# A change to a kernel

A Trainium2 kernel in raw Bass. Each change is traced through the code before it is run; then its result is given, and at the end why.

## The kernel

This version passes the check below.

~~~python
from contextlib import ExitStack
import concourse.bass as bass
from concourse import mybir
ALU = mybir.AluOpType
ACT = mybir.ActivationFunctionType
AX_X = mybir.AxisListType.X
F32 = mybir.dt.float32
BF16 = mybir.dt.bfloat16
EPS = 1e-5
SCORE_SCALE = 1.0 / 64 ** 0.5
def audio_tower(nc, x, tok_pack, emb_pack, weights, rows, out):
    NB, C, T = x.shape
    D = out.shape[2]
    H = T // 2
    NP = NB // 2
    DV = D + 1
    BIG = float(4 * T)
    x_pairs = x.rearrange("(k h) c t -> k (h c) t", h=2)
    out_pairs = out.rearrange("(j b) (a p) d -> j p (b a) d", b=2, p=H)
    with ExitStack() as ctx:
        def sb(name, shape, dt=F32):
            return ctx.enter_context(nc.sbuf_tensor(name, shape, dt))
        def sem(name):
            return ctx.enter_context(nc.semaphore(name))
        def bank(name):
            return ctx.enter_context(nc.psum_tensor(name, [128, 512], F32))
        bank_x = [bank("bank_x0"), bank("bank_x1")]
        bank_np, bank_v, bank_s0, bank_s1, bank_at, bank_o = (
            bank("bank_" + n) for n in ("np", "v", "s0", "s1", "at", "o"))
        x_ps = [t[0:H, 0:2 * D].rearrange("p (a d) -> p a d", a=2) for t in bank_x]
        n1t_ps = bank_np[:, 0:T]
        p_ps = bank_np[:, 0:T]
        v_ps = bank_v[0:H, 0:2 * D].rearrange("p (a d) -> p a d", a=2)
        s_ps = [t[0:H, 0:2 * T].rearrange("p (a t) -> p a t", a=2) for t in (bank_s0, bank_s1)]
        at_ps = bank_at[0:H, 0:2 * T].rearrange("p (c s) -> p c s", c=2)
        o_ps = bank_o[0:H, 0:2 * (D + 2)].rearrange("p (a d) -> p a d", a=2)
        sums_ps = bank_o[0:H, 260:260 + T]
        t2_ps = [t[:, 0:2 * T] for t in bank_x]
        f1_ps = [bank_s0[:, 0:2 * T], bank_v[:, 0:2 * T]]
        y_ps = [t[0:H, :].rearrange("p (n d) -> p n d", d=D) for t in (bank_np, bank_at)]
        tok_w = sb("tok_w", [128, D + 4])
        lin_t = tok_w[:, 0:D]
        conv_b = tok_w[:, D + 3:D + 4]
        lin_c = sb("lin_c", [128, D])
        lin_mean = sb("lin_mean", [128, 1])
        emb_b = sb("emb_b", [C + 1, D])
        emb_mean = sb("emb_mean", [C + 1, 1])
        emb_c = sb("emb_c", [C + 1, D])
        mean_w = sb("mean_w", [C + 1, H])
        cb = sb("cb", [C + 1, D])
        cb_rest = sb("cb_rest", [C + 1, D])
        cb_rest2 = sb("cb_rest2", [C + 1, D])
        cb_hi = sb("cb_hi", [C + 1, D], BF16)
        cb_mid = sb("cb_mid", [C + 1, D], BF16)
        cb_rows = sb("cb_rows", [C + 1, D], BF16)
        warm = sb("warm", [128, 64], BF16)
        ones_b = sb("ones_b", [C + 1, H], BF16)
        w_sb = sb("w_sb", [128, 5 * D + 1])
        wq_t, wk_t, w_v, w1_t, w2_t = (w_sb[:, n * D:(n + 1) * D] for n in range(5))
        b1_col = w_sb[:, 5 * D:5 * D + 1]
        qk_w = sb("qk_w", [128, D])
        rows_sb = sb("rows_sb", [H, 3 * D])
        gamma = rows_sb[:, 0:D]
        beta_4, b2_4 = (rows_sb[:, n * D:(n + 1) * D].unsqueeze(1).broadcast_to((H, 4, D)) for n in (1, 2))
        ones_f = sb("ones_f", [H, H])
        ident = sb("ident", [128, 128])
        neg_half = sb("neg_half", [H, 4])
        eps = sb("eps", [H, 4])
        neg_one = sb("neg_one", [H, 4])
        one = sb("one", [H, 4])
        token_row = sb("token_row", [H, T])
        token_col = sb("token_col", [H, 2])
        x_head = sb("x_head", [128, 4, T + 2])
        x_slot = sb("x_slot", [128, T + 2])
        tap0 = sb("tap0", [128, T])
        tap01 = sb("tap01", [128, T])
        xc = sb("xc", [128, T])
        squared = sb("squared", [H, 4, D])
        var_x = sb("var_x", [H, 4])
        var_x_eps = sb("var_x_eps", [H, 4])
        rstd_x = sb("rstd_x", [H, 4])
        scaled = sb("scaled", [H, 4, D])
        h_all = sb("h_all", [H, NB, 2 * D])
        h_pairs = h_all[:, :, :].rearrange("p (k b) d -> p k (b d)", b=2)
        h_tiles = h_all[:, :, :].rearrange("p (k b) (a d) -> p k (b a) d", b=2, a=2)
        hb_all = sb("hb_all", [H, NP, 4, D])
        bn1 = sb("bn1", [H, 4, 6])
        mv1 = sb("mv1", [H, 4, 2])
        var1_eps = sb("var1_eps", [H, 4])
        neg_mean1 = sb("neg_mean1", [H, 4])
        rstd1 = sb("rstd1", [H, 4])
        shift1 = sb("shift1", [H, 4])
        n1 = [sb(f"n1_{p}", [H, 2, D]) for p in range(2)]
        n1t = [sb(f"n1t{p}", [128, T]) for p in range(2)]
        pt = [sb(f"pt{p}", [128, T]) for p in range(2)]
        v_sb = [sb(f"v{p}", [H, 2, DV]) for p in range(2)]
        neg_max = [sb(f"neg_max{p}", [H, 2]) for p in range(2)]
        a_sb = [sb(f"a{p}", [H, 2, T]) for p in range(2)]
        at_sb = [sb(f"at{p}", [H, 2, T]) for p in range(2)]
        row_sum = sb("row_sum", [H, 2])
        sum_diag = sb("sum_diag", [H, T])
        least = sb("least", [H, 1])
        cand0 = sb("cand0", [H, T])
        cand = sb("cand", [H, T])
        c0 = sb("c0", [H, 1])
        keep = sb("keep", [H, 2])
        rinv = sb("rinv", [H, 2])
        rinv_keep = sb("rinv_keep", [H, 2])
        bn2 = sb("bn2", [H, 4, 6])
        mv2 = sb("mv2", [H, 4, 2])
        var2_eps = sb("var2_eps", [H, 4])
        mean2 = sb("mean2", [H, NP, 4])
        rstd2 = sb("rstd2", [H, NP, 4])
        n2 = [sb(f"n2_{p}", [H, 4, D]) for p in range(2)]
        n2t = [sb(f"n2t{p}", [128, 2 * T]) for p in range(2)]
        g_sb = [sb(f"g{p}", [128, 2 * T]) for p in range(2)]
        landed_head = [sem(f"landed_x{k}") for k in range(4)]
        landed_x, landed_tok, landed_emb, landed_w, landed_rows, out_done = (
            sem(n) for n in ("landed_x", "landed_tok", "landed_emb", "landed_w", "landed_rows", "out_done"))
        pads_zeroed, roots_consts, ident_zeroed, ident_ready, ones_ready, v_ones, iota_ready, tri_ready = (
            sem(n) for n in ("pads_zeroed", "roots_consts", "ident_zeroed", "ident_ready", "ones_ready",
                             "v_ones", "iota_ready", "tri_ready"))
        mean_w_ready, lin_centred, emb_centred, cb_mm, cb_ready, setup_step, qk_mm, qk_ready = (
            sem(n) for n in ("mean_w_ready", "lin_centred", "emb_centred", "cb_mm", "cb_ready", "setup_step",
                             "qk_mm", "qk_ready"))
        means_step, warm_ready = sem("means_step"), sem("warm_ready")
        tap0_ready, tap01_ready, conv_ready = (
            sem(n) for n in ("tap0_ready", "tap01_ready", "conv_ready"))
        xvar_ready, xvar_eps_ready, rstd_x_ready, x_scaled, h_ready = (
            sem(n) for n in ("xvar_ready", "xvar_eps_ready",
                             "rstd_x_ready", "x_scaled", "h_ready"))
        bn1_ready, stats1, eps1_ready, negm1_ready, rstd1_ready, shift1_ready, hb_ready = (
            sem(n) for n in ("bn1_ready", "stats1", "eps1_ready", "negm1_ready", "rstd1_ready",
                             "shift1_ready", "hb_ready"))
        stats2, eps2_ready, mean2_ready, rstd2_ready = (
            sem(n) for n in ("stats2", "eps2_ready", "mean2_ready", "rstd2_ready"))
        n2_ready, t2_mm, n2t_ready, f1_mm, gelu_ready, y_mm, y_ready = (
            sem(n) for n in ("n2_ready", "t2_mm", "n2t_ready", "f1_mm", "gelu_ready", "y_mm", "y_ready"))
        x_mm, n1_ready, n1t_mm, n1t_ready, p_mm, p_ready, v_mm, v_ready = (
            sem(n) for n in ("x_mm", "n1_ready", "n1t_mm", "n1t_ready", "p_mm", "p_ready", "v_mm", "v_ready"))
        s_mm, max_ready, exp_ready, at_mm, at_ready, o_mm, rinv_ready, keep_applied, resid_ready, bn2_ready = (
            sem(n) for n in ("s_mm", "max_ready", "exp_ready", "at_mm", "at_ready", "o_mm", "rinv_ready",
                             "keep_applied", "resid_ready", "bn2_ready"))
        sums_diagonal, sums_spread, sums_used = (
            sem(n) for n in ("sums_diagonal", "sums_spread", "sums_used"))
        def after(value, first):
            return not isinstance(value, int) or value >= first
        WARM = (12, 3, 3, 3)
        block = ctx.enter_context(nc.Block())
        @block.sync
        def _(sp):
            sp.dma_start(x_head[:, 0, 1:T + 1], x_pairs[0]).then_inc(landed_head[0], 16)
            sp.dma_start(x_head[:, 1, 1:T + 1], x_pairs[1]).then_inc(landed_head[1], 16)
            sp.dma_start(w_sb[:, :], weights).then_inc(landed_w, 16)
            sp.dma_start(x_head[:, 2, 1:T + 1], x_pairs[2]).then_inc(landed_head[2], 16)
            sp.dma_start(x_head[:, 3, 1:T + 1], x_pairs[3]).then_inc(landed_head[3], 16)
            sp.dma_start(x_slot[:, 1:T + 1], x_pairs[4]).then_inc(landed_x, 16)
            with sp.Fori(5, NP) as k:
                sp.wait_ge(conv_ready, k)
                sp.dma_start(x_slot[:, 1:T + 1], x_pairs[k]).then_inc(landed_x, 16)
            with sp.Fori(0, NP) as j:
                sp.wait_ge(y_ready, j + 1)
                sp.dma_start(out_pairs[j], hb_all[:, j, :, :]).then_inc(out_done, 16)
            sp.wait_ge(out_done, 16 * NP)
        @block.gpsimd
        def _(pool):
            def first_tap(src):
                pool.tensor_scalar(tap0[:, :], src[:, 0:T], tok_w[:, D:D + 1], conv_b,
                                   ALU.mult, ALU.add).then_inc(tap0_ready, 1)
            def root_x(pair, par=0, m=2):
                tiles, done = slice(2 * par, 2 * par + 2 * m), 2 * pair + par + m
                pool.wait_ge(xvar_ready, 2 * done)
                pool.tensor_tensor(var_x_eps[:, tiles], var_x[:, tiles], eps[:, tiles], ALU.add)\
                    .then_inc(xvar_eps_ready, m)
                pool.wait_ge(xvar_eps_ready, done)
                pool.tensor_tensor(rstd_x[:, tiles], var_x_eps[:, tiles], neg_half[:, tiles], ALU.pow)\
                    .then_inc(rstd_x_ready, m)
            def root_1(pair, par=0, m=2):
                tiles, done = slice(2 * par, 2 * par + 2 * m), 2 * pair + par + m
                pool.wait_ge(stats1, done)
                pool.tensor_tensor(var1_eps[:, tiles], mv1[:, tiles, 1], eps[:, tiles], ALU.add).then_inc(eps1_ready, m)
                pool.tensor_tensor(neg_mean1[:, tiles], mv1[:, tiles, 0], neg_one[:, tiles], ALU.mult)\
                    .then_inc(negm1_ready, m)
                pool.wait_ge(eps1_ready, done)
                if after(done, 3):
                    pool.wait_ge(n1_ready, done - 2)
                pool.tensor_tensor(rstd1[:, tiles], var1_eps[:, tiles], neg_half[:, tiles], ALU.pow)\
                    .then_inc(rstd1_ready, m)
                pool.wait_ge(negm1_ready, done)
                pool.wait_ge(rstd1_ready, done)
                pool.tensor_tensor(shift1[:, tiles], neg_mean1[:, tiles], rstd1[:, tiles], ALU.mult)\
                    .then_inc(shift1_ready, m)
            def root_2(k):
                pool.wait_ge(stats2, k + 1)
                pool.tensor_tensor(var2_eps[:, :], mv2[:, :, 1], eps[:, :], ALU.add).then_inc(eps2_ready, 1)
                pool.tensor_tensor(mean2[:, k, :], mv2[:, :, 0], one[:, :], ALU.mult).then_inc(mean2_ready, 1)
                pool.wait_ge(eps2_ready, k + 1)
                pool.tensor_tensor(rstd2[:, k, :], var2_eps[:, :], neg_half[:, :], ALU.pow).then_inc(rstd2_ready, 1)
            def add_beta(k):
                pool.wait_ge(x_scaled, 2 * k + 2)
                pool.tensor_tensor(h_tiles[:, k, :, :], scaled[:, :, :], beta_4, ALU.add).then_inc(h_ready, 2)
            def add_b2(k):
                pool.wait_ge(resid_ready, 2 * k + 2)
                pool.tensor_tensor(hb_all[:, k, :, :], h_tiles[:, k, :, :], b2_4, ALU.add).then_inc(hb_ready, 1)
            pool.memset(x_head[:, :, 0:1], 0.0).then_inc(pads_zeroed, 1)
            pool.memset(x_head[:, :, T + 1:T + 2], 0.0).then_inc(pads_zeroed, 1)
            pool.memset(x_slot[:, 0:1], 0.0).then_inc(pads_zeroed, 1)
            pool.memset(x_slot[:, T + 1:T + 2], 0.0).then_inc(pads_zeroed, 1)
            pool.memset(neg_half[:, :], -0.5).then_inc(roots_consts, 1)
            pool.memset(eps[:, :], EPS).then_inc(roots_consts, 1)
            pool.memset(neg_one[:, :], -1.0).then_inc(roots_consts, 1)
            pool.memset(one[:, :], 1.0).then_inc(roots_consts, 1)
            pool.memset(ident[:, :], 0.0).then_inc(ident_zeroed, 1)
            for p in range(2):
                pool.memset(v_sb[p][:, :, D:DV], 1.0).then_inc(v_ones, 1)
            pool.wait_ge(ident_zeroed, 1)
            pool.affine_select(out=ident[:, :], in_=ident[:, :], compare_op=ALU.not_equal, fill=1.0,
                               base=0, pattern=[[-1, 128]], channel_multiplier=1).then_inc(ident_ready, 1)
            pool.wait_ge(pads_zeroed, 4)
            pool.wait_ge(landed_tok, 16)
            pool.wait_ge(landed_head[0], 16)
            first_tap(x_head[:, 0, :])
            pool.iota(token_row[:, :], pattern=[[1, T]], base=0, channel_multiplier=0,
                      allow_small_or_imprecise_dtypes=True).then_inc(iota_ready, 1)
            pool.iota(token_col[:, :], pattern=[[H, 2]], base=0, channel_multiplier=1,
                      allow_small_or_imprecise_dtypes=True).then_inc(iota_ready, 1)
            pool.wait_ge(tap01_ready, 1)
            pool.wait_ge(landed_head[1], 16)
            first_tap(x_head[:, 1, :])
            pool.wait_ge(roots_consts, 4)
            root_x(0, 0, 1)
            root_x(0, 1, 1)
            root_1(0, 0, 1)
            root_x(1, 0, 1)
            root_1(0, 1, 1)
            pool.wait_ge(tap01_ready, 2)
            pool.wait_ge(landed_head[2], 16)
            first_tap(x_head[:, 2, :])
            root_x(1, 1, 1)
            root_1(1, 0, 1)
            pool.wait_ge(landed_head[3], 16)
            pool.wait_ge(tap01_ready, 3)
            first_tap(x_head[:, 3, :])
            root_1(1, 1, 1)
            root_x(2)
            pool.wait_ge(landed_rows, 16)
            add_beta(2)
            pool.wait_ge(landed_x, 16)
            pool.wait_ge(tap01_ready, 4)
            first_tap(x_slot)
            pool.wait_ge(landed_w, 16)
            for w in (w1_t, w2_t):
                pool.affine_select(out=w, in_=w, compare_op=ALU.is_ge, fill=0.0, base=0,
                                   pattern=[[1, D]], channel_multiplier=-1).then_inc(tri_ready, 1)
            with pool.Fori(1, NP - 4) as k:
                root_1(k + 1)
                root_x(k + 2)
                pool.wait_ge(landed_x, 16 * k + 16)
                pool.wait_ge(tap01_ready, k + 4)
                add_beta(k + 2)
                first_tap(x_slot)
                root_2(k - 1)
            for k in range(NP - 4, NP - 2):
                root_1(k + 1)
                root_x(k + 2)
                add_beta(k + 2)
                root_2(k - 1)
            root_1(NP - 1)
            root_2(NP - 3)
            add_b2(0)
            add_b2(1)
            root_2(NP - 2)
            add_b2(2)
            root_2(NP - 1)
            with pool.Fori(3, NP) as k:
                add_b2(k)
        @block.tensor
        def _(pe):
            def turn_n1(b, par):
                pe.wait_ge(n1_ready, b + 1)
                for a in range(2):
                    last = nc.tensor.transpose(n1t_ps[:, a * H:(a + 1) * H], n1[par][:, a, :], ident[0:H, 0:H])
                last.then_inc(n1t_mm, 1)
            def queries(b, par):
                pe.wait_ge(n1t_ready, b + 1)
                nc.tensor.matmul(p_ps, qk_w[:, :], n1t[par][:, :], start=True, stop=True).then_inc(p_mm, 1)
            def values(b, par):
                for a in range(2):
                    last = nc.tensor.matmul(v_ps[:, a, :], n1t[par][:, a * H:(a + 1) * H], w_v,
                                            start=True, stop=True)
                last.then_inc(v_mm, 1)
            def scores(b, par):
                pe.wait_ge(p_ready, b + 1)
                for a in range(2):
                    last = nc.tensor.matmul(s_ps[par][:, a, :], pt[par][:, a * H:(a + 1) * H], n1t[par][:, :],
                                            start=True, stop=True)
                last.then_inc(s_mm, 1)
            def turn_a(b, par):
                pe.wait_ge(exp_ready, b + 1)
                for a in range(2):
                    for c in range(2):
                        last = nc.tensor.transpose(at_ps[:, c, a * H:(a + 1) * H],
                                                   a_sb[par][:, a, c * H:(c + 1) * H], ident[0:H, 0:H])
                last.then_inc(at_mm, 1)
            def attend(b, par):
                pe.wait_ge(at_ready, b + 1)
                if after(b, 1):
                    pe.wait_ge(resid_ready, b)
                for a in range(2):
                    for c in range(2):
                        last = nc.tensor.matmul(o_ps[:, a, 0:DV], at_sb[par][:, c, a * H:(a + 1) * H],
                                                v_sb[par][:, c, :], start=(c == 0), stop=(c == 1))
                last.then_inc(o_mm, 1)
            def project(pair, pars=(0, 1)):
                pe.wait_ge(conv_ready, pair + 1)
                pe.wait_ge(x_scaled, 2 * pair + pars[-1] - 1)
                for a in range(2):
                    for par in pars:
                        half = slice(par * C, (par + 1) * C)
                        nc.tensor.matmul(x_ps[par][:, a, :], xc[half, a * H:(a + 1) * H], lin_c[half, :],
                                         start=True, stop=False)
                    for par in pars:
                        last = nc.tensor.matmul(x_ps[par][:, a, :], ones_b[:, 0:H], cb_rows[:, :],
                                                start=False, stop=True)
                        if a == 1:
                            last.then_inc(x_mm, 1)
            def keep_warm(count):
                for _ in range(count):
                    nc.tensor.matmul(bank_o[0:64, :], warm[:, :], warm[:, :].unsqueeze(1).broadcast_to((128, 8, 64)),
                                     start=True, stop=True)
            pe.wait_ge(warm_ready, 1)
            keep_warm(WARM[0])
            pe.wait_ge(ones_ready, 2)
            pe.wait_ge(mean_w_ready, 2)
            pe.wait_ge(emb_centred, 1)
            nc.tensor.matmul(bank_s0[0:H, 0:D], mean_w[:, :], emb_c[:, :], start=True, stop=True)\
                .then_inc(cb_mm, 1)
            emb_twice = emb_c[:, :].unsqueeze(1).broadcast_to((C + 1, 2, D))
            for par in range(2):
                nc.tensor.matmul(x_ps[par], mean_w[:, :], emb_twice, start=True, stop=False)
            pe.wait_ge(lin_centred, 1)
            pe.wait_ge(conv_ready, 1)
            for par in range(2):
                half = slice(par * C, (par + 1) * C)
                for a in range(2):
                    last = nc.tensor.matmul(x_ps[par][:, a, :], xc[half, a * H:(a + 1) * H], lin_c[half, :],
                                            start=False, stop=(a == 1))
                last.then_inc(x_mm, 1)
            pe.wait_ge(landed_w, 16)
            nc.tensor.matmul(bank_v[:, 0:D], wq_t, wk_t, start=True, stop=True).then_inc(qk_mm, 1)
            pe.wait_ge(cb_ready, 3)
            keep_warm(WARM[1])
            project(1, (0,))
            keep_warm(WARM[2])
            project(1, (1,))
            keep_warm(WARM[3])
            pe.wait_ge(ident_ready, 1)
            turn_n1(0, 0)
            pe.wait_ge(qk_ready, 1)
            queries(0, 0)
            values(0, 0)
            scores(0, 0)
            turn_n1(1, 1)
            queries(1, 1)
            values(1, 1)
            project(2)
            turn_a(0, 0)
            scores(1, 1)
            turn_n1(2, 0)
            pe.wait_ge(v_ones, 2)
            attend(0, 0)
            pe.wait_ge(sums_diagonal, 1)
            nc.tensor.matmul(sums_ps, ones_f[:, :], sum_diag[:, :], start=True, stop=True).then_inc(sums_spread, 1)
            with pe.Fori(1, NP - 2) as k:
                queries(2 * k, 0)
                values(2 * k, 0)
                project(k + 2)
                turn_a(2 * k - 1, 1)
                scores(2 * k, 0)
                turn_n1(2 * k + 1, 1)
                attend(2 * k - 1, 1)
                queries(2 * k + 1, 1)
                values(2 * k + 1, 1)
                turn_a(2 * k, 0)
                scores(2 * k + 1, 1)
                turn_n1(2 * k + 2, 0)
                attend(2 * k, 0)
            for b in range(NB - 4, NB - 1):
                queries(b, b % 2)
                values(b, b % 2)
                turn_a(b - 1, 1 - b % 2)
                scores(b, b % 2)
                turn_n1(b + 1, 1 - b % 2)
                attend(b - 1, 1 - b % 2)
            def turn_n2(j, par):
                pe.wait_ge(n2_ready, j + 1)
                if after(j, 2):
                    pe.wait_ge(n2t_ready, j - 1)
                for n in range(4):
                    last = nc.tensor.transpose(t2_ps[par][:, n * H:(n + 1) * H], n2[par][:, n, :], ident[0:H, 0:H])
                last.then_inc(t2_mm, 1)
            def up(j, par):
                pe.wait_ge(n2t_ready, j + 1)
                if after(j, 2):
                    pe.wait_ge(gelu_ready, j - 1)
                nc.tensor.matmul(f1_ps[par], w1_t, n2t[par][:, :], start=True, stop=True).then_inc(f1_mm, 1)
            def down(j, par):
                pe.wait_ge(gelu_ready, j + 1)
                if after(j, 2):
                    pe.wait_ge(y_ready, j - 1)
                for n in range(4):
                    last = nc.tensor.matmul(y_ps[par][:, n, :], g_sb[par][:, n * H:(n + 1) * H], w2_t,
                                            start=True, stop=True)
                last.then_inc(y_mm, 1)
            queries(NB - 1, 1)
            values(NB - 1, 1)
            turn_n2(0, 0)
            turn_a(NB - 2, 0)
            scores(NB - 1, 1)
            turn_n2(1, 1)
            attend(NB - 2, 0)
            pe.wait_ge(tri_ready, 2)
            up(0, 0)
            turn_a(NB - 1, 1)
            up(1, 1)
            attend(NB - 1, 1)
            turn_n2(2, 0)
            down(0, 0)
            turn_n2(3, 1)
            up(2, 0)
            down(1, 1)
            with pe.Fori(1, NP // 2 - 1) as m:
                turn_n2(2 * m + 2, 0)
                up(2 * m + 1, 1)
                down(2 * m, 0)
                turn_n2(2 * m + 3, 1)
                up(2 * m + 2, 0)
                down(2 * m + 1, 1)
            up(NP - 1, 1)
            down(NP - 2, 0)
            down(NP - 1, 1)
        @block.scalar
        def _(act):
            act.dma_start(tok_w[:, :], tok_pack).then_inc(landed_tok, 16)
            act.dma_start(emb_b[:, :], emb_pack).then_inc(landed_emb, 16)
            act.dma_start(rows_sb[:, :], rows.broadcast_to((H, 3 * D))).then_inc(landed_rows, 16)
            def squares(n):
                nc.scalar.activation(squared[:, n, :], x_ps[n // 2][:, n % 2, :], ACT.Square, scale=float(D) ** -0.5,
                                     accum_out=var_x[:, n:n + 1]).then_inc(xvar_ready, 1)
            def normalize_1(pair, par):
                act.wait_ge(shift1_ready, 2 * pair + 1 + par)
                for a in range(2):
                    n = 2 * par + a
                    last = nc.scalar.activation(n1[par][:, a, :], h_pairs[:, pair, n * D:(n + 1) * D], ACT.Identity,
                                                bias=shift1[:, n:n + 1], scale=rstd1[:, n:n + 1])
                last.then_inc(n1_ready, 1)
            def out_n1t(b, par):
                act.wait_ge(n1t_mm, b + 1)
                nc.scalar.activation(n1t[par][:, :], n1t_ps, ACT.Copy).then_inc(n1t_ready, 1)
            def out_p(b, par):
                act.wait_ge(p_mm, b + 1)
                nc.scalar.activation(pt[par][:, :], p_ps, ACT.Copy).then_inc(p_ready, 1)
            def out_v(b, par):
                act.wait_ge(v_mm, b + 1)
                nc.scalar.activation(v_sb[par][:, :, 0:D], v_ps, ACT.Copy).then_inc(v_ready, 1)
            def exps(b, par):
                act.wait_ge(max_ready, b + 1)
                for a in range(2):
                    last = nc.scalar.activation(a_sb[par][:, a, :], s_ps[par][:, a, :], ACT.Exp,
                                                bias=neg_max[par][:, a:a + 1])
                last.then_inc(exp_ready, 1)
            def out_at(b, par):
                act.wait_ge(at_mm, b + 1)
                nc.scalar.activation(at_sb[par][:, :, :], at_ps, ACT.Copy).then_inc(at_ready, 1)
            def step(k, xs=True):
                normalize_1(k, 1)
                out_p(2 * k, 0)
                out_v(2 * k, 0)
                if xs:
                    act.wait_ge(x_mm, 2 * k + 6)
                    squares(0)
                    squares(1)
                out_at(2 * k - 1, 1)
                if xs:
                    squares(2)
                    squares(3)
                out_n1t(2 * k + 1, 1)
                exps(2 * k, 0)
                out_p(2 * k + 1, 1)
                normalize_1(k + 1, 0)
                out_at(2 * k, 0)
                out_v(2 * k + 1, 1)
                out_n1t(2 * k + 2, 0)
                exps(2 * k + 1, 1)
            def head_squares(b, par):
                act.wait_ge(x_mm, b + 1)
                squares(2 * par)
                squares(2 * par + 1)
            head_squares(0, 0)
            head_squares(1, 1)
            act.wait_ge(qk_mm, 1)
            nc.scalar.activation(qk_w[:, :], bank_v[:, 0:D], ACT.Copy, scale=SCORE_SCALE).then_inc(qk_ready, 1)
            head_squares(2, 0)
            normalize_1(0, 0)
            out_n1t(0, 0)
            head_squares(3, 1)
            out_p(0, 0)
            out_v(0, 0)
            normalize_1(0, 1)
            out_n1t(1, 1)
            exps(0, 0)
            normalize_1(1, 0)
            out_p(1, 1)
            out_v(1, 1)
            act.wait_ge(x_mm, 6)
            squares(0)
            out_at(0, 0)
            for n in range(1, 4):
                squares(n)
            out_n1t(2, 0)
            exps(1, 1)
            with act.Fori(1, NP - 2) as k:
                step(k)
            step(NP - 2, xs=False)
            def out_n2t(j, par):
                act.wait_ge(t2_mm, j + 1)
                if after(j, 2):
                    act.wait_ge(f1_mm, j - 1)
                nc.scalar.activation(n2t[par][:, :], t2_ps[par], ACT.Copy).then_inc(n2t_ready, 1)
            def gelu(j, par):
                act.wait_ge(f1_mm, j + 1)
                nc.scalar.activation(g_sb[par][:, :], f1_ps[par], ACT.Gelu, bias=b1_col).then_inc(gelu_ready, 1)
            normalize_1(NP - 1, 1)
            out_p(NB - 2, 0)
            out_v(NB - 2, 0)
            out_at(NB - 3, 1)
            out_n1t(NB - 1, 1)
            exps(NB - 2, 0)
            out_p(NB - 1, 1)
            out_v(NB - 1, 1)
            out_n2t(0, 0)
            out_at(NB - 2, 0)
            out_n2t(1, 1)
            exps(NB - 1, 1)
            out_at(NB - 1, 1)
            gelu(0, 0)
            with act.Fori(1, NP // 2) as m:
                for par in (1, 0):
                    out_n2t(2 * m + 1 - par, 1 - par)
                    gelu(2 * m - par, par)
            gelu(NP - 1, 1)
        @block.vector
        def _(dve):
            steps = [0]
            def chain(ins):
                steps[0] += 1
                ins.then_inc(setup_step, 1)
                dve.wait_ge(setup_step, steps[0])
            def second_tap(k, src):
                if isinstance(k, int) and k >= 1:
                    dve.wait_ge(conv_ready, k)
                dve.wait_ge(tap0_ready, k + 1)
                nc.vector.scalar_tensor_tensor(tap01[:, :], src[:, 1:T + 1], tok_w[:, D + 1:D + 2], tap0[:, :],
                                               ALU.mult, ALU.add).then_inc(tap01_ready, 1)
            def third_tap(k, src):
                dve.wait_ge(tap01_ready, k + 1)
                if after(k, 1):
                    dve.wait_ge(x_mm, 2 * k)
                nc.vector.scalar_tensor_tensor(xc[:, :], src[:, 2:T + 2], tok_w[:, D + 2:D + 3], tap01[:, :],
                                               ALU.mult, ALU.add).then_inc(conv_ready, 1)
            def scale_x(pair, par=0, m=2):
                done = 2 * pair + par + m
                dve.wait_ge(rstd_x_ready, done)
                for n in range(2 * par, 2 * par + 2 * m):
                    last = nc.vector.scalar_tensor_tensor(scaled[:, n, :], x_ps[n // 2][:, n % 2, :], rstd_x[:, n:n + 1],
                                                          gamma, ALU.mult, ALU.mult)
                last.then_inc(x_scaled, m)
            def stats_1(pair, par=0, m=2):
                dve.wait_ge(h_ready, 2 * pair + par + m)
                for n in range(2 * par, 2 * par + 2 * m):
                    last = nc.vector.bn_stats(bn1[:, n, :], h_pairs[:, pair, n * D:(n + 1) * D])
                last.then_inc(bn1_ready, m)
            def aggregate_1(par=0, m=2):
                for n in range(2 * par, 2 * par + 2 * m):
                    last = nc.vector.bn_aggr(mv1[:, n, :], bn1[:, n, :])
                last.then_inc(stats1, m)
            def head(pair, par):
                b = 2 * pair + par
                scale_x(pair, par, 1)
                dve.wait_ge(x_scaled, b + 1)
                nc.vector.tensor_tensor(h_tiles[:, pair, 2 * par:2 * par + 2, :], scaled[:, 2 * par:2 * par + 2, :],
                                        beta_4[:, 0:2, :], ALU.add).then_inc(h_ready, 1)
                stats_1(pair, par, 1)
                dve.wait_ge(bn1_ready, b + 1)
                if b >= 2:
                    dve.wait_ge(shift1_ready, b - 1)
                aggregate_1(par, 1)
            def row_max(b, par):
                dve.wait_ge(s_mm, b + 1)
                nc.vector.tensor_reduce(neg_max[par][:, :], s_ps[par], AX_X, ALU.max, negate=True).then_inc(max_ready, 1)
            def residual(b):
                dve.wait_ge(o_mm, b + 1)
                nc.vector.reciprocal(rinv[:, :], o_ps[:, :, D]).then_inc(rinv_ready, 1)
                dve.wait_ge(rinv_ready, b + 1)
                nc.vector.tensor_tensor(rinv_keep[:, :], rinv[:, :], keep[:, :], ALU.mult).then_inc(keep_applied, 1)
                dve.wait_ge(keep_applied, b + 1)
                for a in range(2):
                    h = h_all[:, b, a * D:(a + 1) * D]
                    last = nc.vector.scalar_tensor_tensor(h, o_ps[:, a, 0:D], rinv_keep[:, a:a + 1], h,
                                                          ALU.mult, ALU.add)
                last.then_inc(resid_ready, 1)
            def stats_2(k, par):
                dve.wait_ge(resid_ready, 2 * k + 1 + par)
                for n in (2 * par, 2 * par + 1):
                    last = nc.vector.bn_stats(bn2[:, n, :], h_pairs[:, k, n * D:(n + 1) * D])
                last.then_inc(bn2_ready, 1)
            def aggregate_2():
                for n in range(4):
                    last = nc.vector.bn_aggr(mv2[:, n, :], bn2[:, n, :])
                last.then_inc(stats2, 1)
            nc.vector.memset(warm[:, :], 1.0).then_inc(warm_ready, 1)
            nc.vector.memset(mean_w[0:C, :], 1.0 / C).then_inc(mean_w_ready, 1)
            nc.vector.memset(mean_w[C:C + 1, :], 1.0).then_inc(mean_w_ready, 1)
            nc.vector.memset(ones_b[:, :], 1.0).then_inc(ones_ready, 1)
            nc.vector.memset(ones_f[:, :], 1.0).then_inc(ones_ready, 1)
            chain(nc.vector.memset(cb_rows[:, :], 0.0))
            dve.wait_ge(landed_tok, 16)
            nc.vector.tensor_reduce(lin_mean[:, :], lin_t, AX_X, ALU.add).then_inc(means_step, 1)
            dve.wait_ge(landed_emb, 16)
            nc.vector.tensor_reduce(emb_mean[:, :], emb_b[:, :], AX_X, ALU.add).then_inc(means_step, 1)
            dve.wait_ge(means_step, 2)
            nc.vector.tensor_scalar(lin_mean[:, :], lin_mean[:, :], 1.0 / D, None, ALU.mult).then_inc(means_step, 1)
            nc.vector.tensor_scalar(emb_mean[:, :], emb_mean[:, :], 1.0 / D, None, ALU.mult).then_inc(means_step, 1)
            dve.wait_ge(means_step, 4)
            nc.vector.tensor_scalar(emb_c[:, :], emb_b[:, :], emb_mean[:, :], None, ALU.subtract)\
                .then_inc(emb_centred, 1)
            second_tap(0, x_head[:, 0, :])
            nc.vector.tensor_scalar(lin_c[:, :], lin_t, lin_mean[:, :], None, ALU.subtract).then_inc(lin_centred, 1)
            third_tap(0, x_head[:, 0, :])
            dve.wait_ge(cb_mm, 1)
            cb_ps = bank_s0[0:C + 1, 0:D]
            chain(nc.vector.tensor_copy(cb_hi[:, :], cb_ps))
            chain(nc.vector.tensor_tensor(cb_rest[:, :], cb_ps, cb_hi[:, :], ALU.subtract))
            chain(nc.vector.tensor_copy(cb_mid[:, :], cb_rest[:, :]))
            chain(nc.vector.tensor_tensor(cb_rest2[:, :], cb_rest[:, :], cb_mid[:, :], ALU.subtract))
            nc.vector.tensor_copy(cb_rows[0:1, :], cb_hi[0:1, :]).then_inc(cb_ready, 1)
            nc.vector.tensor_copy(cb_rows[32:33, :], cb_mid[32:33, :]).then_inc(cb_ready, 1)
            nc.vector.tensor_copy(cb_rows[64:65, :], cb_rest2[64:65, :]).then_inc(cb_ready, 1)
            second_tap(1, x_head[:, 1, :])
            third_tap(1, x_head[:, 1, :])
            dve.wait_ge(landed_rows, 16)
            head(0, 0)
            head(0, 1)
            head(1, 0)
            second_tap(2, x_head[:, 2, :])
            third_tap(2, x_head[:, 2, :])
            row_max(0, 0)
            head(1, 1)
            second_tap(3, x_head[:, 3, :])
            dve.wait_ge(exp_ready, 1)
            chain(nc.vector.tensor_reduce(row_sum[:, :], s_ps[0], AX_X, ALU.add))
            for a in range(2):
                last = nc.vector.tensor_scalar(sum_diag[:, a * H:(a + 1) * H], ident[0:H, 0:H], row_sum[:, a:a + 1],
                                               None, ALU.mult)
            last.then_inc(sums_diagonal, 1)
            row_max(1, 1)
            third_tap(3, x_head[:, 3, :])
            dve.wait_ge(sums_spread, 1)
            chain(nc.vector.tensor_reduce(least[:, :], sums_ps, AX_X, ALU.min))
            chain(nc.vector.tensor_scalar(cand0[:, :], sums_ps, least[:, :], BIG, ALU.is_gt, ALU.mult))
            scale_x(2)
            dve.wait_ge(iota_ready, 2)
            chain(nc.vector.tensor_tensor(cand[:, :], cand0[:, :], token_row[:, :], ALU.add))
            chain(nc.vector.tensor_reduce(c0[:, :], cand[:, :], AX_X, ALU.min))
            chain(nc.vector.tensor_scalar(keep[:, :], token_col[:, :], c0[:, :], None, ALU.not_equal))
            with dve.Fori(1, NP - 3) as k:
                residual(2 * k - 2)
                stats_1(k + 1)
                dve.wait_ge(bn1_ready, 2 * k + 4)
                second_tap(k + 3, x_slot)
                aggregate_1()
                third_tap(k + 3, x_slot)
                row_max(2 * k, 0)
                stats_2(k - 1, 0)
                residual(2 * k - 1)
                stats_2(k - 1, 1)
                scale_x(k + 2)
                dve.wait_ge(bn2_ready, 2 * k)
                row_max(2 * k + 1, 1)
                aggregate_2()
            def finish(j, par):
                dve.wait_ge(y_mm, j + 1)
                dve.wait_ge(hb_ready, j + 1)
                nc.vector.tensor_tensor(hb_all[:, j, :, :], y_ps[par], hb_all[:, j, :, :],
                                        ALU.add).then_inc(y_ready, 1)
            def normalize_2(j, par):
                dve.wait_ge(mean2_ready, j + 1)
                dve.wait_ge(rstd2_ready, j + 1)
                if after(j, 2):
                    dve.wait_ge(t2_mm, j - 1)
                for n in range(4):
                    last = nc.vector.tensor_scalar(n2[par][:, n, :], h_pairs[:, j, n * D:(n + 1) * D],
                                                   mean2[:, j, n:n + 1], rstd2[:, j, n:n + 1],
                                                   ALU.subtract, ALU.mult)
                last.then_inc(n2_ready, 1)
            for k in range(NP - 3, NP):
                residual(2 * k - 2)
                if k < NP - 1:
                    stats_1(k + 1)
                    dve.wait_ge(bn1_ready, 2 * k + 4)
                    aggregate_1()
                else:
                    normalize_2(1, 1)
                row_max(2 * k, 0)
                stats_2(k - 1, 0)
                residual(2 * k - 1)
                if k < NP - 2:
                    scale_x(k + 2)
                elif k < NP - 1:
                    normalize_2(0, 0)
                row_max(2 * k + 1, 1)
                stats_2(k - 1, 1)
                dve.wait_ge(bn2_ready, 2 * k)
                dve.wait_ge(rstd2_ready, k - 1)
                aggregate_2()
            residual(NB - 2)
            stats_2(NP - 1, 0)
            normalize_2(2, 0)
            residual(NB - 1)
            stats_2(NP - 1, 1)
            dve.wait_ge(bn2_ready, NB)
            dve.wait_ge(rstd2_ready, NP - 1)
            aggregate_2()
            for j in range(3, NP + 4):
                if j < NP:
                    normalize_2(j, j % 2)
                if j >= 4:
                    finish(j - 4, j % 2)
def kernel(x, L0_tok_conv_w, L0_tok_conv_b, L0_tok_lin_w, L0_tok_lin_b, L0_tok_emb, L0_tok_ln_g, L0_tok_ln_b,
           L0_attn_kernel, L0_ffn_W1, L0_ffn_b1, L0_ffn_W2, L0_ffn_b2):
    import numpy as np
    import concourse.bacc as bacc
    from concourse.bass_utils import run_bass_kernel_spmd
    tok = np.concatenate([L0_tok_lin_w.T, L0_tok_conv_w[:, 0, :], L0_tok_conv_b[:, None]], axis=1)
    arrays = {
        "x_dram": np.ascontiguousarray(x),
        "tok_dram": np.ascontiguousarray(np.concatenate([tok, tok], axis=0)),
        "emb_dram": np.ascontiguousarray(np.concatenate([L0_tok_emb, L0_tok_lin_b[None, :]], axis=0)),
        "weights_dram": np.ascontiguousarray(np.concatenate(
            [L0_attn_kernel[0].T, L0_attn_kernel[1].T, L0_attn_kernel[2], L0_ffn_W1.T, L0_ffn_W2.T,
             L0_ffn_b1[:, None]], axis=1)),
        "rows_dram": np.ascontiguousarray(np.concatenate([L0_tok_ln_g, L0_tok_ln_b, L0_ffn_b2])[None, :]),
    }
    nc = bacc.Bacc("TRN2", target_bir_lowering=False, num_devices=1)
    args = [nc.dram_tensor(n, a.shape, mybir.dt.from_np(a.dtype), kind="ExternalInput").ap()
            for n, a in arrays.items()]
    out_shape = (x.shape[0], x.shape[2], L0_tok_lin_w.shape[0])
    args.append(nc.dram_tensor("out_dram", out_shape, F32, kind="ExternalOutput").ap())
    audio_tower(nc, *args)
    r = run_bass_kernel_spmd(nc, [arrays], core_ids=[0])
    return r.results[0]["out_dram"]
~~~

## The check

Each version is built for the chip and then run in the instruction-level simulator with its race detector on. The run must end, and the outputs must be finite and agree with the reference within bounds. A version can fail by a data race, a semaphore race, a deadlock, NaN or inf, wrong values, a read of memory that it has not written, or a refusal by the build. The simulator fills memory that was never written with NaN and refuses most reads of bytes that still belong to an earlier tile.

## Change 1, to the kernel above

~~~diff
--- before.py
+++ after.py
@@ -38,6 +38,7 @@
         t2_ps = [t[:, 0:2 * T] for t in bank_x]
         f1_ps = [bank_s0[:, 0:2 * T], bank_v[:, 0:2 * T]]
         y_ps = [t[0:H, :].rearrange("p (n d) -> p n d", d=D) for t in (bank_np, bank_at)]
+        y_last_ps = bank_x[0][0:H, :].rearrange("p (n d) -> p n d", d=D)
         tok_w = sb("tok_w", [128, D + 4])
         lin_t = tok_w[:, 0:D]
         conv_b = tok_w[:, D + 3:D + 4]
@@ -158,10 +159,14 @@
             with sp.Fori(5, NP) as k:
                 sp.wait_ge(conv_ready, k)
                 sp.dma_start(x_slot[:, 1:T + 1], x_pairs[k]).then_inc(landed_x, 16)
-            with sp.Fori(0, NP) as j:
-                sp.wait_ge(y_ready, j + 1)
+            with sp.Fori(0, NP - 1) as j:
+                sp.wait_ge(y_ready, 2 * j + 2)
                 sp.dma_start(out_pairs[j], hb_all[:, j, :, :]).then_inc(out_done, 16)
-            sp.wait_ge(out_done, 16 * NP)
+            for b in (NB - 2, NB - 1):
+                sp.wait_ge(y_ready, b + 1)
+                tiles = slice(2 * (b % 2), 2 * (b % 2) + 2)
+                sp.dma_start(out_pairs[NP - 1][:, tiles, :], hb_all[:, NP - 1, tiles, :]).then_inc(out_done, 16)
+            sp.wait_ge(out_done, 16 * (NP + 1))
         @block.gpsimd
         def _(pool):
             def first_tap(src):
@@ -361,9 +366,9 @@
             values(0, 0)
             scores(0, 0)
             turn_n1(1, 1)
+            project(2)
             queries(1, 1)
             values(1, 1)
-            project(2)
             turn_a(0, 0)
             scores(1, 1)
             turn_n1(2, 0)
@@ -404,14 +409,16 @@
                 if after(j, 2):
                     pe.wait_ge(gelu_ready, j - 1)
                 nc.tensor.matmul(f1_ps[par], w1_t, n2t[par][:, :], start=True, stop=True).then_inc(f1_mm, 1)
-            def down(j, par):
+            def down(j, par, banks=None):
                 pe.wait_ge(gelu_ready, j + 1)
                 if after(j, 2):
-                    pe.wait_ge(y_ready, j - 1)
+                    pe.wait_ge(y_ready, 2 * j - 2)
                 for n in range(4):
-                    last = nc.tensor.matmul(y_ps[par][:, n, :], g_sb[par][:, n * H:(n + 1) * H], w2_t,
+                    bank = banks[n // 2] if banks else y_ps[par]
+                    last = nc.tensor.matmul(bank[:, n, :], g_sb[par][:, n * H:(n + 1) * H], w2_t,
                                             start=True, stop=True)
-                last.then_inc(y_mm, 1)
+                    if n % 2:
+                        last.then_inc(y_mm, 1)
             queries(NB - 1, 1)
             values(NB - 1, 1)
             turn_n2(0, 0)
@@ -438,7 +445,7 @@
                 down(2 * m + 1, 1)
             up(NP - 1, 1)
             down(NP - 2, 0)
-            down(NP - 1, 1)
+            down(NP - 1, 1, (y_ps[1], y_last_ps))
         @block.scalar
         def _(act):
             act.dma_start(tok_w[:, :], tok_pack).then_inc(landed_tok, 16)
@@ -510,13 +517,14 @@
             out_n1t(1, 1)
             exps(0, 0)
             normalize_1(1, 0)
-            out_p(1, 1)
-            out_v(1, 1)
             act.wait_ge(x_mm, 6)
             squares(0)
+            squares(1)
+            out_p(1, 1)
+            squares(2)
+            out_v(1, 1)
+            squares(3)
             out_at(0, 0)
-            for n in range(1, 4):
-                squares(n)
             out_n1t(2, 0)
             exps(1, 1)
             with act.Fori(1, NP - 2) as k:
@@ -665,21 +673,19 @@
             last.then_inc(sums_diagonal, 1)
             row_max(1, 1)
             third_tap(3, x_head[:, 3, :])
+            scale_x(2)
             dve.wait_ge(sums_spread, 1)
             chain(nc.vector.tensor_reduce(least[:, :], sums_ps, AX_X, ALU.min))
             chain(nc.vector.tensor_scalar(cand0[:, :], sums_ps, least[:, :], BIG, ALU.is_gt, ALU.mult))
-            scale_x(2)
             dve.wait_ge(iota_ready, 2)
             chain(nc.vector.tensor_tensor(cand[:, :], cand0[:, :], token_row[:, :], ALU.add))
+            stats_1(2)
             chain(nc.vector.tensor_reduce(c0[:, :], cand[:, :], AX_X, ALU.min))
+            dve.wait_ge(bn1_ready, 6)
+            dve.wait_ge(shift1_ready, 4)
+            aggregate_1()
             chain(nc.vector.tensor_scalar(keep[:, :], token_col[:, :], c0[:, :], None, ALU.not_equal))
-            with dve.Fori(1, NP - 3) as k:
-                residual(2 * k - 2)
-                stats_1(k + 1)
-                dve.wait_ge(bn1_ready, 2 * k + 4)
-                second_tap(k + 3, x_slot)
-                aggregate_1()
-                third_tap(k + 3, x_slot)
+            def from_scores(k):
                 row_max(2 * k, 0)
                 stats_2(k - 1, 0)
                 residual(2 * k - 1)
@@ -688,11 +694,24 @@
                 dve.wait_ge(bn2_ready, 2 * k)
                 row_max(2 * k + 1, 1)
                 aggregate_2()
-            def finish(j, par):
-                dve.wait_ge(y_mm, j + 1)
+            residual(0)
+            second_tap(4, x_slot)
+            third_tap(4, x_slot)
+            from_scores(1)
+            with dve.Fori(2, NP - 3) as k:
+                residual(2 * k - 2)
+                stats_1(k + 1)
+                dve.wait_ge(bn1_ready, 2 * k + 4)
+                second_tap(k + 3, x_slot)
+                aggregate_1()
+                third_tap(k + 3, x_slot)
+                from_scores(k)
+            def finish(j, y, first=0, m=2):
+                tiles = slice(2 * first, 2 * first + 2 * m)
                 dve.wait_ge(hb_ready, j + 1)
-                nc.vector.tensor_tensor(hb_all[:, j, :, :], y_ps[par], hb_all[:, j, :, :],
-                                        ALU.add).then_inc(y_ready, 1)
+                dve.wait_ge(y_mm, 2 * j + first + m)
+                nc.vector.tensor_tensor(hb_all[:, j, tiles, :], y[:, tiles, :], hb_all[:, j, tiles, :],
+                                        ALU.add).then_inc(y_ready, m)
             def normalize_2(j, par):
                 dve.wait_ge(mean2_ready, j + 1)
                 dve.wait_ge(rstd2_ready, j + 1)
@@ -726,16 +745,19 @@
             residual(NB - 2)
             stats_2(NP - 1, 0)
             normalize_2(2, 0)
+            normalize_2(3, 1)
             residual(NB - 1)
             stats_2(NP - 1, 1)
             dve.wait_ge(bn2_ready, NB)
             dve.wait_ge(rstd2_ready, NP - 1)
             aggregate_2()
-            for j in range(3, NP + 4):
-                if j < NP:
-                    normalize_2(j, j % 2)
-                if j >= 4:
-                    finish(j - 4, j % 2)
+            for j in range(4, NP):
+                normalize_2(j, j % 2)
+                finish(j - 4, y_ps[j % 2])
+            for j in range(NP - 4, NP - 1):
+                finish(j, y_ps[j % 2])
+            finish(NP - 1, y_ps[1], 0, 1)
+            finish(NP - 1, y_last_ps, 1, 1)
 def kernel(x, L0_tok_conv_w, L0_tok_conv_b, L0_tok_lin_w, L0_tok_lin_b, L0_tok_emb, L0_tok_ln_g, L0_tok_ln_b,
            L0_attn_kernel, L0_ffn_W1, L0_ffn_b1, L0_ffn_W2, L0_ffn_b2):
     import numpy as np
~~~

### Trace

1. Hunks in order.
- `y_last_ps`: a new view of bank_x[0], partitions 0:H, four tiles of D.
- sync: the output loop stops at NP - 1 and waits `2 * j + 2`. Two half-pair DMAs follow, and the final wait is 16 * (NP + 1).
- tensor: `project(2)` moves ahead of `queries(1, 1)`.
- `down`: increments y_mm after n = 1 and n = 3, waits `2 * j - 2`, and takes optional banks. The last call uses (y_ps[1], y_last_ps).
- scalar: the four squares of pair 2 are interleaved with `out_p(1, 1)` and `out_v(1, 1)`, all before `out_at(0, 0)`.
- vector head: `scale_x(2)` moves ahead of the sums_spread wait. `stats_1(2)` and `aggregate_1()` move between the keep chains.
- vector loop: trip 1 is peeled, with `from_scores` holding the shared tail.
- `finish`: takes a view, a first half and a count.
- vector tail: `normalize_2(3, 1)` comes before `residual(NB - 1)`, and the finish schedule is rewritten.

2. Shapes. `half` and the 128-partition xc give C = 64. The y view has four tiles in 512 floats, so D = 128; the t2 views need 2T <= 512. NB is not printed. Parity in `up(NP - 1, 1)` makes NP even, and `Fori(5, NP)` suggests NP >= 6.

3. Can `project(2)` block PE for ever? It waits conv_ready 3 and x_scaled 2*2 + 1 - 1 = 4. DVE gives 3 in `third_tap(2)` and 4 in `head(1, 1)`. Between them is `row_max(0, 0)`, which needs s_mm 1, and `scores(0, 0)` is earlier on PE. `head(1, 1)` needs rstd_x_ready 4, hence xvar_ready 8 from `head_squares(3, 1)`, whose x_mm 4 comes from `project(1, (1,))`. Its shift1_ready 2 comes from `root_1(0, 1, 1)`. None of these needs queries(1, 1).

4. ACT now waits x_mm 6 before `out_p(1, 1)`. Counting x_mm: 2 from the initial matmuls, 3 and 4 from pair 1, 6 from project(2), all issued before PE needs p_ready 2. The preceding `normalize_1(1, 0)` needs shift1_ready 3, which Pool produces from stats1 3 and n1_ready 1. After squares(0) and squares(1), out_p gets p_mm 2 and out_v gets v_mm 2. PE meanwhile passes turn_a(0,0) on exp_ready 1 and scores on p_ready 2, then waits at_ready 1, which the delayed out_at supplies after squares(3). No cycle appears.

5. Is anything overwritten by those moves? squares write var_x after x_mm 6, which follows x_scaled 4, hence Pool's var_x reads. values(1,1) rewrites bank_v only after n1t_ready 2, and ACT's out_v(0,0) precedes out_n1t(1,1) in its strict FIFO. turn_n1(2,0) rewrites bank_np after p_ready 2. turn_a(1,1) rewrites bank_at after exp_ready 2, behind out_at(0,0).

6. Early `scale_x(2)`: rstd_x_ready 6 needs Pool's root_x(2), behind root_1(1,1,1) with stats1 4 and n1_ready 2, and first_tap(3) with tap01_ready 3; all are already supplied. It needs xvar_ready 12, so every square of bank_x is complete and ACT and DVE do not meet there. PE's project(3) waits x_scaled 6. The old reader of scaled, head(1,1), finished by h_ready 4.

7. Early `stats_1(2)` waits h_ready 6: 4 from the heads plus 2 from add_beta(2), which needs x_scaled 6 and landed_rows. Could that add meet an earlier h_ready wait? No, x_scaled 6 follows all head waits. bn1_ready reaches 4 + 2 = 6, as waited. mv1 is overwritten after `shift1_ready, 4`; Pool's shift follows both mv1 reads through eps1_ready and negm1_ready. bn1's earlier reads completed at stats1 4, behind rstd_x_ready 6.

8. Releasing stats1 6 early lets Pool enter root_1(2). It writes rstd1 and shift1 only after n1_ready 4, so normalize_1(1,1) keeps its operands. That needs ACT step(1), reachable once row_max(1,1) has given max_ready 2. The interleaved chains still wait cand before c0, c0 before keep, and keep before residual(0).

9. Peeled trip k = 1: residual(0); second_tap(4) with conv_ready 4 and tap0_ready 5; third_tap(4) with x_mm 8. project(3) needs conv_ready 4 and x_scaled 6, both present. Pool's trip 1 waits tap01_ready 5 and landed_x 32; the second follows conv_ready 5. scale_x(3) gets rstd_x_ready 8, and scaled is free because h_ready 6 was waited. row_max and stats counts match the old body.
Trip k = 2: stats_1(3) waits h_ready 8 and bn1_ready 8; tap0_ready 6 follows root_1(2), protecting mv1. A middle trip k has the same relation: tap0_ready k + 4 follows root_1(k). The last trip NP - 4 leaves bn1_ready 2*NP - 4, and the static k = NP - 3 waits 2*NP - 2 after adding 2. All agree.

10. Tail counts. Each down adds 2 to y_mm, so finish(j) waits 2j + 2 and y_ready becomes 2j + 2. down(j) waits 2j - 2, exactly finish(j - 2): down(2) waits 2, down(NP - 1) waits 2NP - 4. With m = 1, the last finishes wait 2NP - 1 and 2NP. Sync waits 2j + 2, then NB - 1 and NB. DMAs total (NP - 1) + 2 = NP + 1.

11. Is bank_x[0] free for y_last_ps? Its last other writer is turn_n2(NP - 2, 0), read by out_n2t. `up(NP - 2, 0)` waited n2t_ready NP - 1 before down(NP - 1), so that read finished. Tiles 2 and 3 occupy columns 256:512 of one bank, and each matmul has start=True. The early half-finish reads bank_at while PE may still write bank_x[0]. The Trainium skill's PSUM page makes collisions a matter of bank and quadrant, so separate banks are safe. The n = 1 increment sits on the matmul itself, a completion signal, and PE matmuls complete in order.

12. The last DMAs: first half touches hb tiles 0:2 while DVE writes 2:4, which is disjoint. In out_pairs, b stride T*D is twice a stride H*D, so slicing the merged dimension is regular. Local `bank` in down shadows only inside down.

13. `normalize_2(3, 1)` early: t2_mm 2 comes from turn_n2(1,1), already before attend(NB - 2), which residual(NB - 2) waited on. rstd2_ready 4 needs stats2 4; NP - 1 >= 5 aggregates exist. For NP = 6 Pool's root_2(3) precedes add_b2(0), so no wait blocks it. n2[1] is free at t2_mm 2. Later finishes pair j with j % 2, and (j - 4) % 2 equals it. down(2m) waits on finish(2m - 2), which follows normalize_2(2m + 2), needing t2_mm 2m + 1 already given.

14. Weighing: no count, bank or order breaks. The riskiest new access is PE's write into bank_x[0] for the last tiles, closed by `pe.wait_ge(n2t_ready, j + 1)` in up(NP - 2, 0). The forecast is that the version should pass.

Verdict before the run: it passes the check (chance of passing: 91 in 100).

### Result

The version passed the check.

## Why change 1 passed

A near version failed with a data race:

~~~text
PsumBankConflict: PSUM bank conflict (core 0): DVE READ(bank_at) and the earlier PE WRITE(bank_at) both use PSUM bank 6, partitions 0-31, and nothing orders them: the earlier instruction is PE instruction #398 and engine DVE is only synchronized with PE instructions through #396.
Prior Instruction I-727 :  PE Matmult out=[dt.float32@bank_at_set+384:[[512, 125], [1, 128]]] in=[dt.float32@w_sb_set+512:[[641, 128], [1, 128]], dt.float32@g1_set+375:[[500, 128], [1, 125]]] start_tensor_calc=True stop_tensor_calc=True tile_size=(128, 128) tile_position=(0, 0)  update:S[y_mm]++1
[cut]
~~~

From that version to this one:

~~~diff
--- before.py
+++ after.py
@@ -39,4 +39,5 @@
         f1_ps = [bank_s0[:, 0:2 * T], bank_v[:, 0:2 * T]]
         y_ps = [t[0:H, :].rearrange("p (n d) -> p n d", d=D) for t in (bank_np, bank_at)]
+        y_last_ps = bank_x[0][0:H, :].rearrange("p (n d) -> p n d", d=D)
         tok_w = sb("tok_w", [128, D + 4])
         lin_t = tok_w[:, 0:D]
@@ -409,10 +410,11 @@
                     pe.wait_ge(gelu_ready, j - 1)
                 nc.tensor.matmul(f1_ps[par], w1_t, n2t[par][:, :], start=True, stop=True).then_inc(f1_mm, 1)
-            def down(j, par):
+            def down(j, par, banks=None):
                 pe.wait_ge(gelu_ready, j + 1)
                 if after(j, 2):
                     pe.wait_ge(y_ready, 2 * j - 2)
                 for n in range(4):
-                    last = nc.tensor.matmul(y_ps[par][:, n, :], g_sb[par][:, n * H:(n + 1) * H], w2_t,
+                    bank = banks[n // 2] if banks else y_ps[par]
+                    last = nc.tensor.matmul(bank[:, n, :], g_sb[par][:, n * H:(n + 1) * H], w2_t,
                                             start=True, stop=True)
                     if n % 2:
@@ -444,5 +446,5 @@
             up(NP - 1, 1)
             down(NP - 2, 0)
-            down(NP - 1, 1)
+            down(NP - 1, 1, (y_ps[1], y_last_ps))
         @block.scalar
         def _(act):
@@ -705,9 +707,9 @@
                 third_tap(k + 3, x_slot)
                 from_scores(k)
-            def finish(j, par, first=0, m=2):
+            def finish(j, y, first=0, m=2):
                 tiles = slice(2 * first, 2 * first + 2 * m)
                 dve.wait_ge(hb_ready, j + 1)
                 dve.wait_ge(y_mm, 2 * j + first + m)
-                nc.vector.tensor_tensor(hb_all[:, j, tiles, :], y_ps[par][:, tiles, :], hb_all[:, j, tiles, :],
+                nc.vector.tensor_tensor(hb_all[:, j, tiles, :], y[:, tiles, :], hb_all[:, j, tiles, :],
                                         ALU.add).then_inc(y_ready, m)
             def normalize_2(j, par):
@@ -752,9 +754,9 @@
             for j in range(4, NP):
                 normalize_2(j, j % 2)
-                finish(j - 4, j % 2)
+                finish(j - 4, y_ps[j % 2])
             for j in range(NP - 4, NP - 1):
-                finish(j, j % 2)
-            for b in (NB - 2, NB - 1):
-                finish(NP - 1, 1, b % 2, 1)
+                finish(j, y_ps[j % 2])
+            finish(NP - 1, y_ps[1], 0, 1)
+            finish(NP - 1, y_last_ps, 1, 1)
 def kernel(x, L0_tok_conv_w, L0_tok_conv_b, L0_tok_lin_w, L0_tok_lin_b, L0_tok_emb, L0_tok_ln_g, L0_tok_ln_b,
            L0_attn_kernel, L0_ffn_W1, L0_ffn_b1, L0_ffn_W2, L0_ffn_b2):
~~~

The easiest place to break was the last pair. `finish(NP - 1, y_ps[1], 0, 1)` waits y_mm 2*NP - 1, which `down` gives after n = 1, so VectorE can read bank_at while the matmuls n = 2 and n = 3 are not yet complete. Here `bank = banks[n // 2] if banks else y_ps[par]`, called with `(y_ps[1], y_last_ps)`, puts those two in bank_x[0].

The near version kept all four in bank_at. Its message names the n = 3 matmul: `bank_at_set+384` is 3 * 128, PE instruction #398. DVE is synchronized only through #396, two instructions back, very likely the n = 1 matmul. The columns are disjoint, yet the pair conflicts. The deciding rule is in the message and the PSUM page of the Trainium skill: two engines on one bank and quadrant must be ordered, whatever the address.

bank_x[0] is free by then. `up(NP - 2, 0)` waits n2t_ready NP - 1, so `out_n2t(NP - 2, 0)` has read it, and no later `turn_n2` writes it. The second finish waits y_mm 2*NP. Every other `finish` waits 2*j + 2, a whole `down`. In the starting kernel one increment per `down`, after n = 3, protected the read. On a chip the skill reports wrong reads and an error for such a collision; not run.

The trace in hindsight. The forecast was right. Step 11 decided it: separate banks for the two halves, with bank_x[0] released by the n2t_ready wait; step 10 supplies the counts. Step 2's "NB is not printed" left NP >= 6 resting on a guess from `Fori(5, NP)`, and step 13's case of NP = 6 rests on it too; the pass does not print NP. The message confirms D = 128 and gives H = 125 and 2T = 500, within step 2's bound. The pass settles for the simulator the doubts over the moved `project(2)`, the early `scale_x(2)` and `stats_1(2)`, and the split output DMAs, but says nothing about the chip.

To carry over. When a completion count is split so that a reader starts on half of a matmul group, check which PSUM bank the remaining matmuls write: disjoint columns are not enough, and a substitute bank needs its last reader finished first.
